# A change to a kernel

A Trainium2 kernel in Tile for eight cores. Each change is traced through the code before it is run; then its result is given, and at the end why.

## The inputs

From the reference program:

~~~python
kernel_name = 'mk_adaln_d1_jaxref_r2_a84835'
~~~

The reference program's inputs, by name, type and shape, before any split over the cores:

~~~text
L0_attn_x: bfloat16 [4, 2048, 512]
L0_attn_W_kv_down: bfloat16 [512, 128]
L0_attn_W_k_up: bfloat16 [128, 512]
L0_attn_W_v_up: bfloat16 [128, 512]
L0_attn_W_q: bfloat16 [512, 512]
L0_attn_W_q_rope: bfloat16 [512, 32]
L0_attn_W_k_rope: bfloat16 [128, 32]
L0_attn_W_o: bfloat16 [512, 512]
L0_ffn_W_r: bfloat16 [512, 512]
L0_ffn_W_k: bfloat16 [512, 512]
L0_ffn_W_v: bfloat16 [512, 512]
L0_ffn_mu_r: bfloat16 [512]
L0_ffn_mu_k: bfloat16 [512]
L0_c: bfloat16 [4, 512]
L0_wmod: bfloat16 [512, 3072]
~~~

## The kernel

This version passes the check below.

~~~python
import numpy as np
import concourse.bass as bass
from concourse import mybir
F32 = mybir.dt.float32
BF16 = mybir.dt.bfloat16
ACT = mybir.ActivationFunctionType
OP = mybir.AluOpType
T = 2048
D = 512
NH = 16
def input_shard_spec():
    return {
        "L0_attn_x": (("core_a", "core_b"), None, None),
        "L0_c": (("core_a", "core_b"), None),
    }
def _tables():
    inv = 1.0 / 10000.0 ** (np.arange(0, 32, 2, dtype=np.float32) / 32)
    fr = np.outer(np.arange(T, dtype=np.float32), inv.astype(np.float32)).astype(np.float32)
    cos, sin = np.cos(fr).T, np.sin(fr).T
    cs = np.concatenate([cos, cos, -sin, sin], axis=0).astype(np.float32)
    sel = np.zeros((2, 128, 2), np.float32)
    sel[0, :, 0] = 1.0
    sel[1, :, 1] = 1.0
    return np.ascontiguousarray(cs), sel
def kernel(tc, ins, outs):
    nc = tc.nc
    out = outs[0]
    x_d = ins["L0_attn_x"]
    cs_np, sel_np = _tables()
    cs_d = nc.inline_tensor(cs_np, name="rope_cs")
    sel_d = nc.inline_tensor(sel_np, name="half_sel")
    pid = nc.partition_id()
    half = pid % 2
    peer = pid + 1 - 2 * half
    offs = [512 * half, 512 * (3 - half), 512 * (1 - half), 1024 * (1 - half)]
    from contextlib import ExitStack
    with ExitStack() as st:
        E = st.enter_context
        cst = E(tc.tile_pool(name="cst", bufs=1))
        tmp = E(tc.tile_pool(name="tmp", bufs=2))
        ptp = E(tc.tile_pool(name="ptp", bufs=4))
        post = E(tc.tile_pool(name="post", bufs=1))
        ps_s = E(tc.tile_pool(name="ps_s", bufs=2, space=bass.MemoryType.PSUM))
        ps_a = E(tc.tile_pool(name="ps_a", bufs=1, space=bass.MemoryType.PSUM))
        ps_m = E(tc.tile_pool(name="ps_m", bufs=2, space=bass.MemoryType.PSUM))
        dr = E(tc.tile_pool(name="dr", bufs=1, space=bass.MemoryType.DRAM))
        cnt = [0]
        def mtile(shape, dt=F32):
            cnt[0] += 1
            return ps_m.tile(shape, dt, tag="m", name=f"m{cnt[0]}")
        x_own = cst.tile([128, 8, D], BF16, name="x_own")
        tabs = {}
        sel = cst.tile([128, 2], F32, name="sel")
        def xsrc(j):
            return x_d[0, bass.ds(offs[j], 512), :].rearrange("(t p) d -> p t d", p=128)
        nc.sync.dma_start(out=x_own[:, 0:4, :], in_=xsrc(0))
        cT = cst.tile([128, 4], BF16, name="cT")
        nc.scalar.dma_start(out=cT[:], in_=ins["L0_c"][:, :].rearrange("o (k p) -> p (o k)", p=128))
        wm_v = ins["L0_wmod"][:, :].rearrange("(k p) n -> p k n", p=128)
        def load_w(name, key, cols, eng):
            t = cst.tile([128, 4, cols], BF16, name=name)
            eng.dma_start(out=t[:], in_=ins[key][:, :].rearrange("(k p) n -> p k n", p=128))
            return t
        wms = {}
        def load_wm(n, eng):
            wms[n] = tmp.tile([128, 4, 512], BF16, tag="ld", name=f"wm{n}", bufs=4)
            eng.dma_start(out=wms[n][:], in_=wm_v[:, :, 512 * n:512 * (n + 1)])
        load_wm(0, nc.scalar)
        load_wm(1, nc.scalar)
        wkvd = load_w("wkvd", "L0_attn_W_kv_down", 128, nc.sync)
        wku = cst.tile([128, 512], BF16, name="wku")
        nc.sync.dma_start(out=wku[:], in_=ins["L0_attn_W_k_up"][:, :])
        wvu = cst.tile([128, 512], BF16, name="wvu")
        nc.sync.dma_start(out=wvu[:], in_=ins["L0_attn_W_v_up"][:, :])
        wkr = cst.tile([128, 64], BF16, name="wkr")
        nc.sync.dma_start(out=wkr[:, 0:32], in_=ins["L0_attn_W_k_rope"][:, :])
        wqr = cst.tile([128, 4, 64], BF16, name="wqr")
        nc.sync.dma_start(out=wqr[:, :, 0:32], in_=ins["L0_attn_W_q_rope"][:, :].rearrange("(k p) n -> p k n", p=128))
        wq = load_w("wq", "L0_attn_W_q", 512, nc.sync)
        nc.sync.dma_start(out=sel[:], in_=sel_d[bass.ds(half, 1), :, :].rearrange("o p n -> p (o n)"))
        def load_tab(j):
            tabs[j] = tmp.tile([64, 512], F32, tag="tab", name=f"tab{j}")
            nc.sync.dma_start(out=tabs[j][:], in_=cs_d[:, bass.ds(offs[j], 512)])
        load_tab(0)
        load_tab(1)
        nc.sync.dma_start(out=x_own[:, 4:8, :], in_=xsrc(1))
        xt = {0: x_own[:, 0:4, :], 1: x_own[:, 4:8, :]}
        wo = load_w("wo", "L0_attn_W_o", 512, nc.sync)
        muk = cst.tile([128, 4], BF16, name="muk")
        mur = cst.tile([128, 4], BF16, name="mur")
        nc.sync.dma_start(out=muk[:], in_=ins["L0_ffn_mu_k"][:].rearrange("(k p) -> p k", p=128))
        nc.sync.dma_start(out=mur[:], in_=ins["L0_ffn_mu_r"][:].rearrange("(k p) -> p k", p=128))
        ident = cst.tile([128, 128], BF16, name="ident")
        nc.gpsimd.memset(ident[:], 0.0)
        nc.gpsimd.affine_select(out=ident[:], in_=ident[:], compare_op=OP.not_equal, fill=1.0, base=0, pattern=[[-1, 128]], channel_multiplier=1)
        mhalf = cst.tile([128, 8], F32, name="mhalf")
        nc.gpsimd.memset(mhalf[:], -0.5)
        nc.vector.tensor_copy(wkr[:, 32:48], wkr[:, 16:32])
        nc.vector.tensor_copy(wkr[:, 48:64], wkr[:, 0:16])
        nc.vector.tensor_copy(wqr[:, :, 32:48], wqr[:, :, 16:32])
        nc.vector.tensor_copy(wqr[:, :, 48:64], wqr[:, :, 0:16])
        cth = cst.tile([128, 4], F32, name="cth")
        nc.scalar.activation(cth[:], cT[:], ACT.Tanh, scale=0.5)
        sT = cst.tile([128, 4], BF16, name="sT")
        ch = cst.tile([128, 4], F32, name="ch")
        nc.vector.tensor_scalar(ch[:], cT[:], 0.5, None, OP.mult)
        nc.vector.scalar_tensor_tensor(sT[:], cth[:], 1.0, ch[:], OP.add, OP.mult)
        sTb = cst.tile([128, 4, 128], BF16, name="sTb")
        nc.vector.tensor_copy(sTb[:], sT[:].unsqueeze(2).broadcast_to([128, 4, 128]))
        mods = cst.tile([128, 16], F32, name="mods")
        def colmods(n, dst0, plus):
            p = mtile([128, 4])
            for j in range(4):
                for k in range(4):
                    nc.tensor.matmul(p[:, j:j + 1], wms[n][:, k, 128 * j:128 * (j + 1)], sT[:, k:k + 1], start=(k == 0), stop=(k == 3))
            nc.vector.tensor_scalar(mods[:, dst0:dst0 + 4], p[:], plus, None, OP.add)
        colmods(0, 0, 0.0)
        colmods(1, 4, 1.0)
        gab = cst.tile([128, D], BF16, name="gab")
        gbb = cst.tile([128, D], BF16, name="gbb")
        wop = wo
        def gate_row(n, dst, k2):
            p = mtile([128, D])
            for k in range(4):
                nc.tensor.matmul(p[:], sTb[:, k, :], wms[n][:, k, :], start=(k == 0), stop=(k == 3))
            sg = post.tile([128, D], BF16, tag="d", name=f"sg{n}", bufs=2)
            nc.vector.tensor_scalar(sg[:], p[:], 0.0, 2.0, OP.is_ge, OP.mult)
            nc.vector.tensor_scalar(sg[:], sg[:], -1.0, None, OP.add)
            ab = post.tile([128, D], F32, tag="u", name=f"ab{n}")
            nc.vector.tensor_tensor(ab[:], p[:], sg[:], OP.mult)
            yield
            nc.vector.tensor_scalar(ab[:], ab[:], 0.25, k2, OP.max, OP.mult)
            nc.vector.tensor_tensor(dst[:], ab[:], sg[:], OP.mult)
            yield
        wT = {}
        def ffn_weight(name, key):
            nat = tmp.tile([128, 4, D], BF16, tag="ld", name=f"nat_{name}", bufs=4)
            nc.sync.dma_start(out=nat[:], in_=ins[key][:, :].rearrange("(k p) n -> p k n", p=128))
            t = cst.tile([128, 4, D], BF16, name=f"wT_{name}")
            wT[name] = t
            def step(c):
                def f():
                    p = mtile([128, 4, 128], BF16)
                    for k in range(4):
                        nc.tensor.transpose(p[:, k, :], nat[:, k, 128 * c:128 * (c + 1)], ident[:])
                    if name == "v":
                        nc.vector.tensor_tensor(t[:, c, :], p[:].rearrange("p a b -> p (a b)"), gbb[:], OP.mult)
                    else:
                        nc.vector.tensor_copy(t[:, c, :], p[:].rearrange("p a b -> p (a b)"))
                return f
            return [step(c) for c in range(4)]
        kp = cst.tile([128, 8, T], BF16, name="kp")
        qp = cst.tile([128, 8, 1024], BF16, name="qp")
        qf = qp
        vp = cst.tile([128, 16, NH, 33], BF16, name="vp")
        nc.gpsimd.memset(vp[:, :, :, 32:33], 1.0)
        ctx = [dict() for _ in range(4)]
        def evac(j, n, o, i):
            if j < 2 and n % 2 == 0:
                nc.scalar.copy(o, i)
            else:
                nc.vector.tensor_copy(o, i)
        def pro_h(j):
            x, cx = xt[j], ctx[j]
            mv = tmp.tile([128, 4, 2], F32, tag="mv", name=f"mv{j}")
            ve = tmp.tile([128, 4], F32, tag="ve", name=f"ve{j}")
            rs = tmp.tile([128, 4], F32, tag="rs", name=f"rs{j}")
            xn = tmp.tile([128, 4, D], BF16, tag="xn", name=f"xn{j}", bufs=1)
            for t in range(4):
                bs = tmp.tile([128, 6], F32, tag="bs", name=f"bs{j}_{t}")
                nc.vector.bn_stats(bs[:], x[:, t, :])
                nc.vector.bn_aggr(mv[:, t, :], bs[:])
                if t == 1 and j:
                    yield
            nc.vector.tensor_scalar(ve[:], mv[:, :, 1], 1e-5, None, OP.add)
            nc.gpsimd.tensor_tensor(rs[:], ve[:], mhalf[:, 0:4], OP.pow)
            yield
            for t in range(4):
                nc.vector.tensor_scalar(xn[:, t, :], x[:, t, :], mv[:, t, 0:1], rs[:, t:t + 1], OP.subtract, OP.mult)
            yield
            hT = tmp.tile([128, 4, 512], BF16, tag="hT", name=f"hT{j}")
            cx["hT"] = hT
            for c in range(4):
                p = mtile([128, 4, 128], BF16)
                for t in range(4):
                    nc.tensor.transpose(p[:, t, :], xn[:, t, 128 * c:128 * (c + 1)], ident[:])
                o = hT[:, c, :]
                i = p[:].rearrange("p a b -> p (a b)")
                if c % 2 == 0:
                    nc.scalar.activation(o, i, ACT.Identity, bias=mods[:, c:c + 1], scale=mods[:, 4 + c:5 + c])
                else:
                    nc.vector.tensor_scalar(o, i, mods[:, 4 + c:5 + c], mods[:, c:c + 1], OP.mult, OP.add)
                yield
            p = mtile([128, 512])
            for c in range(4):
                nc.tensor.matmul(p[:], wkvd[:, c, :], hT[:, c, :], start=(c == 0), stop=(c == 3))
            ck = tmp.tile([128, 512], BF16, tag="ck", name=f"ck{j}")
            nc.vector.tensor_copy(ck[:], p[:])
            cx["ck"] = ck
            yield
            incs[f"ck{j}"] = cc.remote_dma_broadcast_einops(gck[j], ck[:], remote_sem=cc.sems[10 + j], repeat="R p f -> S R p f")
        def pro_recv():
            for j in range(2):
                cc.wait_inc(cc.sems[10 + j], incs[f"ck{j}"], acquire=[gck[j]])
            for j, sl in ((3, 1 - half), (2, 0)):
                if j == 3:
                    load_tab(3)
                ck = tmp.tile([128, 512], BF16, tag="cko", name=f"ck{j}")
                src = gck_t[bass.ds(sl, 1), :, :, :] if j == 3 else gck_t[0:1, :, :, :]
                src = src.rearrange("a (b h) p f -> a b h p f", h=2)[:, bass.ds(pid // 2, 1), bass.ds(1 - half, 1)]
                nc.sync.dma_start(out=ck[:], in_=src.rearrange("a b h p f -> p (a b h f)"))
                ctx[j]["ck"] = ck
        def rope(which, j):
            cx, c0 = ctx[j], 512 * j
            p = mtile([128, 512])
            if which == "k":
                nc.tensor.matmul(p[0:64, :], wkr[:], cx["ck"][:], start=True, stop=True)
            else:
                for c in range(4):
                    nc.tensor.matmul(p[0:64, :], wqr[:, c, :], cx["hT"][:, c, :], start=(c == 0), stop=(c == 3))
            t1 = tmp.tile([32, 512], F32, tag="t1", name=f"t1{which}{j}", bufs=1)
            t2 = tmp.tile([32, 512], F32, tag="t2", name=f"t2{which}{j}", bufs=1)
            nc.vector.tensor_tensor(t1[:], p[0:32, :], tabs[j][0:32, :], OP.mult)
            nc.vector.tensor_tensor(t2[:], p[32:64, :], tabs[j][32:64, :], OP.mult)
            r = tmp.tile([32, 512], BF16, tag="rp", name=f"rp{which}{j}")
            nc.vector.tensor_tensor(r[:], t1[:], t2[:], OP.add)
            dst = kp if which == "k" else qp
            for a in (32, 96):
                nc.sync.dma_start(out=dst[a:a + 32, :, c0:c0 + 512], in_=r[:].unsqueeze(1).broadcast_to([32, 8, 512]))
        def up(which, j):
            cx, c0 = ctx[j], 512 * j
            u = tmp.tile([128, 4, 512], BF16, tag="up", name=f"up{which}{j}")
            for m in range(4):
                p = mtile([128, 512])
                if which == "k":
                    nc.tensor.matmul(p[:], wku[:, 128 * m:128 * (m + 1)], cx["ck"][:], start=True, stop=True)
                else:
                    for c in range(4):
                        nc.tensor.matmul(p[:], wq[:, c, 128 * m:128 * (m + 1)], cx["hT"][:, c, :], start=(c == 0), stop=(c == 3))
                evac(j, m, u[:, m, :], p[:])
                if m < 3:
                    yield
            dst = kp if which == "k" else qp
            for a in range(4):
                lo = 64 * (a % 2)
                nc.sync.dma_start(out=dst[lo:lo + 32, (a // 2)::2, c0:c0 + 512], in_=u[32 * a:32 * (a + 1), :, :])
            yield
        def pro_k(j):
            rope("k", j)
            yield
            yield from up("k", j)
        def pro_q(j):
            rope("q", j)
            yield
            yield from up("q", j)
        def pro_v(j):
            for t in range(4):
                p = mtile([128, 512])
                nc.tensor.matmul(p[:], ctx[j]["ck"][:, 128 * t:128 * (t + 1)], wvu[:], start=True, stop=True)
                evac(j, t, vp[:, 4 * j + t, :, 0:32], p[:].rearrange("p (h d) -> p h d", d=32))
                yield
        def s_qf(p):
            def f():
                t = tmp.tile([128, 512], BF16, tag="qft", name=f"qft{p}", bufs=1)
                nc.vector.tensor_scalar(t[:], qp[:, p, 512:1024], sel[:, 0:1], None, OP.mult)
                u = tmp.tile([128, 512], BF16, tag="qfu", name=f"qfu{p}", bufs=1)
                nc.vector.tensor_scalar(u[:], qp[:, p, 0:512], sel[:, 1:2], None, OP.mult)
                nc.vector.tensor_tensor(qf[:, p, 0:512], t[:], u[:], OP.add)
            return f
        olow = [cst.tile([128, NH, 33], F32, name=f"olow{i}") for i in range(4)]
        ohx = [cst.tile([128, NH, 33], F32, name=f"ohx{i}") for i in range(4)]
        def segment(kind, i, on_start=None, on_end=None):
            def setup():
                if on_start:
                    on_start()
                if kind == "L":
                    return qp[:, :, 128 * i:128 * (i + 1)]
                if kind == "F":
                    return qf[:, :, 128 * i:128 * (i + 1)]
                return qp[:, :, 512 + 128 * i:512 + 128 * (i + 1)]
            if kind == "L":
                kts, diag = [i] + list(range(i)), i
            elif kind == "F":
                kts, diag = [12, 13, 14, 15], -1
            else:
                kts, diag = [4 + i] + list(range(4, 4 + i)) + [0, 1, 2, 3, 8, 9, 10, 11], 4 + i
            blocks = [(p, kt) for p in range(8) for kt in kts]
            c = {"acc": None, "q": None}
            out_groups = []
            for g0 in range(0, len(blocks), 4):
                out_groups.append(group(kind, i, g0, blocks, diag, c, setup, on_end))
            return out_groups
        def group(kind, i, g0, blocks, diag, c, setup, on_end):
            grp = blocks[g0:g0 + 4]
            st = {}
            def score():
                if g0 == 0:
                    c["q"] = setup()
                q = c["q"]
                s = ps_s.tile([128, 2, 512], F32, tag="s", name=f"s{kind}{i}_{g0}")
                for b, (p, kt) in enumerate(grp):
                    for h in range(2):
                        nc.tensor.matmul(
                            s[:, h, 128 * b:128 * (b + 1)],
                            kp[64 * h:64 * (h + 1), p, 128 * kt:128 * (kt + 1)],
                            q[64 * h:64 * (h + 1), p, :],
                            start=True, stop=True,
                        )
                pt = ptp.tile([128, 2, 512], BF16, tag="pt", name=f"pt{kind}{i}_{g0}")
                nc.scalar.activation(pt[:], s[:], ACT.Exp, scale=0.125)
                for b, (p, kt) in enumerate(grp):
                    if kt == diag:
                        a = pt[:, :, 128 * b:128 * (b + 1)]
                        nc.gpsimd.affine_select(out=a, in_=a, compare_op=OP.is_ge, fill=0.0, base=0, pattern=[[0, 2], [1, 128]], channel_multiplier=-1)
                st["pt"] = pt
            def pv():
                pt = st["pt"]
                total = 4 * (len(blocks) // 8) * 2
                for b, (p, kt) in enumerate(grp):
                    n = g0 + b
                    part = p // 4
                    if n % (len(blocks) // 2) == 0:
                        c["acc"] = [ps_a.tile([128, 512], F32, tag=f"acc{r}", name=f"acc{kind}{i}_{part}_{r}") for r in range(2)]
                        c["n"] = 0
                    acc = c["acc"]
                    for h in range(2):
                        hd = 2 * p + h
                        for r in range(2):
                            nc.tensor.matmul(
                                acc[r][:, 33 * (hd - 8 * part):33 * (hd - 8 * part + 1)],
                                pt[64 * r:64 * (r + 1), h, 128 * b:128 * (b + 1)], vp[64 * r:64 * (r + 1), kt, hd, :],
                                start=(c["n"] == 0), stop=(c["n"] == total - 1), skip_group_check=True,
                            )
                        c["n"] += 1
                    if c["n"] == total:
                        finish_half(kind, i, part, acc)
                if g0 + 4 >= len(blocks) and on_end:
                    on_end()
            return score, pv
        def finish_half(kind, i, part, acc):
            a0, a1 = (acc[r][:, 0:264].rearrange("p (h d) -> p h d", d=33) for r in range(2))
            lo, hx = olow[i][:, 8 * part:8 * part + 8, :], ohx[i][:, 8 * part:8 * part + 8, :]
            if kind == "L":
                nc.vector.tensor_copy(lo, a0)
                nc.vector.tensor_tensor(lo, a1, lo, OP.add)
            elif kind == "F":
                nc.vector.tensor_copy(hx, a0)
                nc.vector.tensor_tensor(hx, a1, hx, OP.add)
                nc.vector.scalar_tensor_tensor(lo, hx, sel[:, 1:2], lo, OP.mult, OP.add)
            else:
                nc.vector.scalar_tensor_tensor(hx, hx, sel[:, 0:1], a0, OP.mult, OP.add)
                nc.vector.tensor_tensor(hx, a1, hx, OP.add)
        h2 = [cst.tile([128, 4, 513], BF16, name=f"h2_{s}") for s in range(2)]
        x2s = [x_own[:, r, :] for r in range(8)]
        def post_attn(hi, i):
            o = ohx[i] if hi else olow[i]
            r = 4 * hi + i
            c = {}
            rc = post.tile([128, NH, 1], F32, tag="rc", name=f"rc{r}")
            nc.vector.reciprocal(rc[:], o[:, :, 32:33])
            an = post.tile([128, NH, 32], BF16, tag="an", bufs=2, name=f"an{r}")
            nc.vector.tensor_tensor(an[:], o[:, :, 0:32], rc[:].broadcast_to([128, NH, 32]), OP.mult)
            yield
            p = mtile([128, 4, 128], BF16)
            anf = an[:].rearrange("p h d -> p (h d)")
            for k in range(4):
                nc.tensor.transpose(p[:, k, :], anf[:, 128 * k:128 * (k + 1)], ident[:])
            aT = post.tile([128, 4, 128], BF16, tag="aT", bufs=2, name=f"aT{r}")
            nc.vector.tensor_copy(aT[:], p[:])
            yield
            p = mtile([128, D])
            for k in range(4):
                nc.tensor.matmul(p[:], aT[:, k, :], wop[:, k, :], start=(k == 0), stop=(k == 3))
            x2 = x2s[r]
            nc.vector.tensor_tensor(x2, p[:], x2, OP.add)
            bs = post.tile([128, 6], F32, tag="bs2", bufs=2, name=f"bs2{r}")
            nc.vector.bn_stats(bs[:], x2)
            mv = post.tile([128, 2], F32, tag="mv2", bufs=3, name=f"mv2{r}")
            nc.vector.bn_aggr(mv[:], bs[:])
            ve = post.tile([128, 1], F32, tag="ve2", bufs=2, name=f"ve2{r}")
            nc.vector.tensor_scalar(ve[:], mv[:, 1:2], 1e-5, None, OP.add)
            rs = post.tile([128, 1], F32, tag="rs2", bufs=3, name=f"rs2{r}")
            nc.gpsimd.tensor_tensor(rs[:], ve[:], mhalf[:, 0:1], OP.pow)
            yield
            xn = post.tile([128, D], BF16, tag="xn2", bufs=2, name=f"xn2{r}")
            nc.vector.tensor_scalar(xn[:], x2, mv[:, 0:1], rs[:], OP.subtract, OP.mult)
            yield
            p = mtile([128, 4, 128], BF16)
            for k in range(4):
                nc.tensor.transpose(p[:, k, :], xn[:, 128 * k:128 * (k + 1)], ident[:])
            for k in range(4):
                nc.vector.tensor_scalar(h2[hi][:, k, 1 + 128 * i:1 + 128 * (i + 1)], p[:, k, :], mods[:, 12 + k:13 + k], mods[:, 8 + k:9 + k], OP.mult, OP.add)
            yield
        gath = [dr.tile([8, 128, D], BF16, name=f"gath{r}") for r in range(8)]
        def post_ffn(hi, i):
            r = 4 * hi + i
            c = {}
            cur = h2[hi][:, :, 1 + 128 * i:1 + 128 * (i + 1)]
            prv = h2[hi][:, :, 128 * i:128 * (i + 1)]
            d = post.tile([128, 4, 128], BF16, tag="d", bufs=2, name=f"d{r}")
            nc.gpsimd.tensor_tensor(d[:], cur, prv, OP.subtract)
            yield
            for nm, mu in (("k", muf[:, 0:4]), ("r", muf[:, 4:8])):
                xk = post.tile([128, 4, 128], BF16, tag="x" + nm, bufs=2, name=f"x{nm}{r}")
                for k in range(4):
                    nc.vector.scalar_tensor_tensor(xk[:, k, :], d[:, k, :], mu[:, k:k + 1], prv[:, k, :], OP.mult, OP.add)
                c[nm] = xk
                yield
            p = mtile([128, 4, 128])
            for m in range(4):
                for k in range(4):
                    nc.tensor.matmul(p[:, m, :], wT["k"][:, k, 128 * m:128 * (m + 1)], c["k"][:, k, :], start=(k == 0), stop=(k == 3))
            rl = post.tile([128, 4, 128], BF16, tag="rl", name=f"rl{r}")
            nc.vector.tensor_scalar(rl[:], p[:], 0.0, None, OP.max)
            ka = post.tile([128, 4, 128], BF16, tag="ka", bufs=2, name=f"ka{r}")
            nc.vector.tensor_tensor(ka[:], rl[:], rl[:], OP.mult)
            yield
            p = mtile([128, D])
            for k in range(4):
                nc.tensor.matmul(p[:], c["r"][:, k, :], wT["r"][:, k, :], start=(k == 0), stop=(k == 3))
            th = post.tile([128, D], BF16, tag="th", bufs=2, name=f"th{r}")
            nc.scalar.activation(th[:], p[:], ACT.Tanh, scale=0.5)
            yield
            p = mtile([128, D])
            for k in range(4):
                nc.tensor.matmul(p[:], ka[:, k, :], wT["v"][:, k, :], start=(k == 0), stop=(k == 3))
            u = post.tile([128, D], F32, tag="u", name=f"u{r}")
            nc.vector.scalar_tensor_tensor(u[:], th[:], 1.0, p[:], OP.add, OP.mult)
            ob = post.tile([128, D], BF16, tag="ob", name=f"ob{r}", bufs=3)
            nc.vector.tensor_tensor(ob[:], u[:], x2s[r], OP.add)
            yield
            send(r, ob)
        gck_t = dr.tile([2, 8, 128, 512], BF16, name="gck")
        gck = [gck_t[0], gck_t[1]]
        halo_l = cst.tile([128, 8, 4], BF16, name="halo_l")
        halo_h = cst.tile([128, 8, 4], BF16, name="halo_h")
        cc = E(tc.collective(replica_groups=[list(range(8))], shared_outs=[g[:] for g in gath] + [halo_l[:], halo_h[:], gck_t[:]], sems=12))
        incs = {}
        def send(r, ob):
            incs[r] = cc.remote_dma_broadcast_einops(gath[r][:], ob[:], remote_sem=cc.sems[r], repeat="R p f -> S R p f")
        def store(hi, i):
            def f():
                r = 4 * hi + i
                cc.wait_inc(cc.sems[r], incs[r], acquire=[gath[r][:]])
                g = gath[r][:].rearrange("(b h) p f -> h b p f", h=2)
                for hf in range(2):
                    t0 = (512 * (3 - hf) if hi else 512 * hf) + 128 * i
                    nc.sync.dma_start(out=out[:, t0:t0 + 128, :], in_=g[hf])
            return f
        muf = cst.tile([128, 8], F32, name="muf")
        nc.vector.tensor_copy(muf[:, 0:4], muk[:])
        nc.vector.tensor_copy(muf[:, 4:8], mur[:])
        def run(*gens):
            for g in gens:
                for _ in g:
                    pass
        run(pro_h(0), pro_k(0), pro_q(0), pro_v(0))
        for n in (2, 3, 4, 5):
            load_wm(n, nc.sync)
        def g_mods():
            yield from gate_row(2, gab, 1.0)
            for k in range(4):
                nc.vector.tensor_tensor(wo[:, k, :], wo[:, k, :], gab[:], OP.mult)
                if k % 2:
                    yield
            colmods(3, 8, 0.0)
            yield
            colmods(4, 12, 1.0)
            yield
            yield from gate_row(5, gbb, 0.5)
        hsem = {}
        def halo_send(hi):
            def f():
                hs = post.tile([128, 4], BF16, tag="hs", name=f"hs{hi}")
                nc.vector.tensor_copy(hs[:].unsqueeze(2), h2[hi][:, :, 512:513])
                with_halo[hi] = cc2.remote_dma_broadcast_einops(
                    (halo_l, halo_h)[hi][:], hs[:], remote_sem=cc2.sems[8 + hi], repeat="R p c -> S p R c")
            return f
        def halo_recv(hi):
            def f():
                hb = (halo_l, halo_h)[hi]
                cc2.wait_inc(cc2.sems[8 + hi], with_halo[hi], acquire=[hb[:]])
                pr = post.tile([128, 4], BF16, tag="pr", name=f"pr{hi}")
                nc.sync.dma_start(out=pr[:], in_=hb[:].rearrange("p (b h) c -> p b h c", h=2)[:, bass.ds(pid // 2, 1), bass.ds(1 - half, 1), :].rearrange("p b h c -> p (b h c)"))
                col = h2[hi][:, :, 0:1]
                if hi == 0:
                    nc.vector.tensor_scalar(col, pr[:].unsqueeze(2), sel[:, 1:2], None, OP.mult)
                else:
                    t = post.tile([128, 4, 1], F32, tag="prt", name="prt")
                    nc.vector.tensor_scalar(t[:], pr[:].unsqueeze(2), sel[:, 0:1], None, OP.mult)
                    nc.vector.scalar_tensor_tensor(col, h2[0][:, :, 512:513], sel[:, 1:2], t[:], OP.mult, OP.add)
            return f
        with_halo = {}
        cc2 = cc
        active, waiting = [], []
        WIDTH = [2]
        def add(*gens):
            waiting.extend(gens)
        def seq(*parts):
            for p in parts:
                if callable(p):
                    p()
                    yield
                elif isinstance(p, int):
                    for _ in range(p):
                        yield
                else:
                    yield from p
        def stage():
            while len(active) < WIDTH[0] and waiting:
                active.append(waiting.pop(0))
            while active:
                g = active.pop(0)
                try:
                    next(g)
                except StopIteration:
                    if waiting:
                        active.append(waiting.pop(0))
                    continue
                active.append(g)
                return True
            return False
        def drain():
            while stage():
                pass
        def steps(fs):
            for f in fs:
                f()
                yield
        def ffn_w(name, key):
            yield from steps(ffn_weight(name, key))
        def f_start():
            drain()
            for p in range(8):
                s_qf(p)()
            load_tab(2)
            add(up("k", 1), pro_v(1), pro_k(2), pro_v(2))
            add(g_mods())
            for nm, key in (("k", "L0_ffn_W_k"), ("r", "L0_ffn_W_r"), ("v", "L0_ffn_W_v")):
                add(ffn_w(nm, key))
        def low_done():
            add(seq(post_attn(0, 3), halo_send(0), 2), post_attn(0, 0), post_attn(0, 1), seq(post_attn(0, 2), halo_recv(0)))
            add(post_ffn(0, 1), post_ffn(0, 2), post_ffn(0, 0), post_ffn(0, 3))
        def h3_done():
            add(seq(post_attn(1, 3), halo_send(1), 2), seq(store(0, 1), store(0, 2)))
        def h0_done():
            add(seq(post_attn(1, 0), halo_recv(1), store(0, 0), store(0, 3), post_ffn(1, 0)))
        def h1_done():
            add(seq(post_attn(1, 1), post_ffn(1, 1), store(1, 0)))
        groups = []
        for i in (3, 0, 1, 2):
            groups += segment("L", i)
        for i in (3, 0, 1, 2):
            groups += segment("F", i, on_start=f_start if i == 3 else None, on_end=low_done if i == 2 else None)
        hend = {3: h3_done, 0: h0_done, 1: h1_done}
        for i in (3, 0, 1, 2):
            groups += segment("H", i, on_start=drain if i == 3 else None, on_end=hend.get(i))
        add(pro_h(1))
        add(seq(10, lambda: rope("k", 1), pro_q(1)))
        add(seq(pro_recv, 2, pro_k(3), pro_v(3)))
        DEPTH = 2
        E(tc.manual_schedule(engines={mybir.EngineType.PE, mybir.EngineType.Activation, mybir.EngineType.DVE, mybir.EngineType.Pool, mybir.EngineType.SP}))
        credit = 0.0
        for n, (score, pv) in enumerate(groups):
            score()
            credit += 2 if n < 20 else 1.5
            while credit >= 1:
                stage()
                credit -= 1
            if n >= DEPTH:
                groups[n - DEPTH][1]()
        for n in range(len(groups) - DEPTH, len(groups)):
            groups[n][1]()
        add(post_attn(1, 2))
        drain()
        add(post_ffn(1, 2), post_ffn(1, 3))
        drain()
        for i in range(1, 4):
            store(1, i)()
~~~

## The check

Each version is built for the chip and then run in the instruction-level simulator with its race detector on. The run must end, and the outputs must be finite and agree with the reference within bounds. A version can fail by a data race, a semaphore race, a deadlock, NaN or inf, wrong values, a read of memory that it has not written, or a refusal by the build. The simulator fills memory that was never written with NaN and refuses most reads of bytes that still belong to an earlier tile. Tile gives a tile its slot at its first write; tiles of one tag take their slots in the order in which the code first writes them, while other ready work may be reordered; a deadlock over slots is found when the kernel is built. The race detector takes semaphore waits and drains, with what follows from them, as order. Queue order serves between TensorE's matmuls and transposes, except in the row-tile case below; on another engine it does not order a compute instruction's write after an earlier compute instruction's read, whatever the distance. It also counts as data races, when nothing orders them, two engines on one PSUM bank and 32-partition quadrant, reads included; two matmuls from different row tiles of one tiling mode into one bank and quadrant; and two Pool instructions in which different Q7 cores both read or both write the same 16 partitions, the cores being counted from each operand's start partition. A wait on an engine's compute instruction covers its earlier compute instructions. Most reads of SBUF or PSUM bytes last written under another tensor's name are refused, padding included.

## Change 1, to the kernel above

~~~diff
--- before.py
+++ after.py
@@ -114,6 +114,11 @@
                 for k in range(4):
                     nc.tensor.matmul(p[:, j:j + 1], wms[n][:, k, 128 * j:128 * (j + 1)], sT[:, k:k + 1], start=(k == 0), stop=(k == 3))
             nc.vector.tensor_scalar(mods[:, dst0:dst0 + 4], p[:], plus, None, OP.add)
+        wz = ptp.tile([128, 512], BF16, tag="pt", name="wz")
+        nc.vector.memset(wz[:], 0.0)
+        wp = mtile([128, 512])
+        for _ in range(20):
+            nc.tensor.matmul(wp[:], wz[:, 0:128], wz[:], start=True, stop=True)
         colmods(0, 0, 0.0)
         colmods(1, 4, 1.0)
         gab = cst.tile([128, D], BF16, name="gab")
@@ -154,6 +159,12 @@
         qf = qp
         vp = cst.tile([128, 16, NH, 33], BF16, name="vp")
         nc.gpsimd.memset(vp[:, :, :, 32:33], 1.0)
+        done = set()
+        def need(*tags):
+            while not all(t in done for t in tags):
+                yield "W"
+        def mark(tag):
+            done.add(tag)
         ctx = [dict() for _ in range(4)]
         def evac(j, n, o, i):
             if j < 2 and n % 2 == 0:
@@ -197,7 +208,9 @@
             ck = tmp.tile([128, 512], BF16, tag="ck", name=f"ck{j}")
             nc.vector.tensor_copy(ck[:], p[:])
             cx["ck"] = ck
-            yield
+            mark(("ck", j))
+            yield
+            mark(("cks", j))
             incs[f"ck{j}"] = cc.remote_dma_broadcast_einops(gck[j], ck[:], remote_sem=cc.sems[10 + j], repeat="R p f -> S R p f")
         def pro_recv():
             for j in range(2):
@@ -352,14 +365,14 @@
                 nc.vector.tensor_tensor(hx, a1, hx, OP.add)
         h2 = [cst.tile([128, 4, 513], BF16, name=f"h2_{s}") for s in range(2)]
         x2s = [x_own[:, r, :] for r in range(8)]
-        def post_attn(hi, i):
+        def post_attn(hi, i, tail=False):
             o = ohx[i] if hi else olow[i]
             r = 4 * hi + i
             c = {}
             rc = post.tile([128, NH, 1], F32, tag="rc", name=f"rc{r}")
             nc.vector.reciprocal(rc[:], o[:, :, 32:33])
             an = post.tile([128, NH, 32], BF16, tag="an", bufs=2, name=f"an{r}")
-            nc.vector.tensor_tensor(an[:], o[:, :, 0:32], rc[:].broadcast_to([128, NH, 32]), OP.mult)
+            (nc.vector if tail else nc.gpsimd).tensor_tensor(an[:], o[:, :, 0:32], rc[:].broadcast_to([128, NH, 32]), OP.mult)
             yield
             p = mtile([128, 4, 128], BF16)
             anf = an[:].rearrange("p h d -> p (h d)")
@@ -390,6 +403,7 @@
                 nc.tensor.transpose(p[:, k, :], xn[:, 128 * k:128 * (k + 1)], ident[:])
             for k in range(4):
                 nc.vector.tensor_scalar(h2[hi][:, k, 1 + 128 * i:1 + 128 * (i + 1)], p[:, k, :], mods[:, 12 + k:13 + k], mods[:, 8 + k:9 + k], OP.mult, OP.add)
+            mark(("a", hi, i))
             yield
         gath = [dr.tile([8, 128, D], BF16, name=f"gath{r}") for r in range(8)]
         def post_ffn(hi, i):
@@ -397,6 +411,7 @@
             c = {}
             cur = h2[hi][:, :, 1 + 128 * i:1 + 128 * (i + 1)]
             prv = h2[hi][:, :, 128 * i:128 * (i + 1)]
+            yield from need(("a", hi, i), ("a", hi, i - 1) if i else ("halo", hi))
             d = post.tile([128, 4, 128], BF16, tag="d", bufs=2, name=f"d{r}")
             nc.gpsimd.tensor_tensor(d[:], cur, prv, OP.subtract)
             yield
@@ -410,14 +425,16 @@
             for m in range(4):
                 for k in range(4):
                     nc.tensor.matmul(p[:, m, :], wT["k"][:, k, 128 * m:128 * (m + 1)], c["k"][:, k, :], start=(k == 0), stop=(k == 3))
+            yield
             rl = post.tile([128, 4, 128], BF16, tag="rl", name=f"rl{r}")
-            nc.vector.tensor_scalar(rl[:], p[:], 0.0, None, OP.max)
+            nc.scalar.activation(rl[:], p[:], ACT.Relu)
             ka = post.tile([128, 4, 128], BF16, tag="ka", bufs=2, name=f"ka{r}")
             nc.vector.tensor_tensor(ka[:], rl[:], rl[:], OP.mult)
             yield
             p = mtile([128, D])
             for k in range(4):
                 nc.tensor.matmul(p[:], c["r"][:, k, :], wT["r"][:, k, :], start=(k == 0), stop=(k == 3))
+            yield
             th = post.tile([128, D], BF16, tag="th", bufs=2, name=f"th{r}")
             nc.scalar.activation(th[:], p[:], ACT.Tanh, scale=0.5)
             yield
@@ -430,6 +447,7 @@
             nc.vector.tensor_tensor(ob[:], u[:], x2s[r], OP.add)
             yield
             send(r, ob)
+            mark(("s", r))
         gck_t = dr.tile([2, 8, 128, 512], BF16, name="gck")
         gck = [gck_t[0], gck_t[1]]
         halo_l = cst.tile([128, 8, 4], BF16, name="halo_l")
@@ -459,41 +477,50 @@
             load_wm(n, nc.sync)
         def g_mods():
             yield from gate_row(2, gab, 1.0)
+            mark("mk")
             for k in range(4):
                 nc.vector.tensor_tensor(wo[:, k, :], wo[:, k, :], gab[:], OP.mult)
                 if k % 2:
                     yield
             colmods(3, 8, 0.0)
+            mark("mr")
             yield
             colmods(4, 12, 1.0)
             yield
             yield from gate_row(5, gbb, 0.5)
+            mark("mv")
         hsem = {}
-        def halo_send(hi):
-            def f():
-                hs = post.tile([128, 4], BF16, tag="hs", name=f"hs{hi}")
-                nc.vector.tensor_copy(hs[:].unsqueeze(2), h2[hi][:, :, 512:513])
-                with_halo[hi] = cc2.remote_dma_broadcast_einops(
-                    (halo_l, halo_h)[hi][:], hs[:], remote_sem=cc2.sems[8 + hi], repeat="R p c -> S p R c")
-            return f
-        def halo_recv(hi):
-            def f():
-                hb = (halo_l, halo_h)[hi]
-                cc2.wait_inc(cc2.sems[8 + hi], with_halo[hi], acquire=[hb[:]])
-                pr = post.tile([128, 4], BF16, tag="pr", name=f"pr{hi}")
-                nc.sync.dma_start(out=pr[:], in_=hb[:].rearrange("p (b h) c -> p b h c", h=2)[:, bass.ds(pid // 2, 1), bass.ds(1 - half, 1), :].rearrange("p b h c -> p (b h c)"))
-                col = h2[hi][:, :, 0:1]
-                if hi == 0:
-                    nc.vector.tensor_scalar(col, pr[:].unsqueeze(2), sel[:, 1:2], None, OP.mult)
-                else:
-                    t = post.tile([128, 4, 1], F32, tag="prt", name="prt")
-                    nc.vector.tensor_scalar(t[:], pr[:].unsqueeze(2), sel[:, 0:1], None, OP.mult)
-                    nc.vector.scalar_tensor_tensor(col, h2[0][:, :, 512:513], sel[:, 1:2], t[:], OP.mult, OP.add)
-            return f
-        with_halo = {}
-        cc2 = cc
+        def halo(hi):
+            yield from need(("a", hi, 3))
+            hs = post.tile([128, 4], BF16, tag="hs", name=f"hs{hi}")
+            nc.vector.tensor_copy(hs[:].unsqueeze(2), h2[hi][:, :, 512:513])
+            yield
+            hb = (halo_l, halo_h)[hi]
+            n = cc.remote_dma_broadcast_einops(hb[:], hs[:], remote_sem=cc.sems[8 + hi], repeat="R p c -> S p R c")
+            for _ in range(8):
+                yield
+            cc.wait_inc(cc.sems[8 + hi], n, acquire=[hb[:]])
+            pr = post.tile([128, 4], BF16, tag="pr", name=f"pr{hi}")
+            nc.sync.dma_start(out=pr[:], in_=hb[:].rearrange("p (b h) c -> p b h c", h=2)[:, bass.ds(pid // 2, 1), bass.ds(1 - half, 1), :].rearrange("p b h c -> p (b h c)"))
+            for _ in range(5):
+                yield
+            col = h2[hi][:, :, 0:1]
+            if hi == 0:
+                nc.vector.tensor_scalar(col, pr[:].unsqueeze(2), sel[:, 1:2], None, OP.mult)
+            else:
+                t = post.tile([128, 4, 1], F32, tag="prt", name="prt")
+                nc.vector.tensor_scalar(t[:], pr[:].unsqueeze(2), sel[:, 0:1], None, OP.mult)
+                nc.vector.scalar_tensor_tensor(col, h2[0][:, :, 512:513], sel[:, 1:2], t[:], OP.mult, OP.add)
+            mark(("halo", hi))
+            yield
+        def stores(hi, i):
+            yield from need(("s", 4 * hi + i))
+            for _ in range(10):
+                yield
+            store(hi, i)()
+            yield
         active, waiting = [], []
-        WIDTH = [2]
+        WIDTH = [4]
         def add(*gens):
             waiting.extend(gens)
         def seq(*parts):
@@ -507,27 +534,30 @@
                 else:
                     yield from p
         def stage():
-            while len(active) < WIDTH[0] and waiting:
-                active.append(waiting.pop(0))
-            while active:
+            for _ in range(64):
+                while len(active) < WIDTH[0] and waiting:
+                    active.append(waiting.pop(0))
+                if not active:
+                    return False
                 g = active.pop(0)
                 try:
-                    next(g)
+                    r = next(g)
                 except StopIteration:
-                    if waiting:
-                        active.append(waiting.pop(0))
                     continue
                 active.append(g)
-                return True
+                if r != "W":
+                    return True
             return False
         def drain():
             while stage():
                 pass
+            assert not active and not waiting
         def steps(fs):
             for f in fs:
                 f()
                 yield
         def ffn_w(name, key):
+            yield from need("m" + name)
             yield from steps(ffn_weight(name, key))
         def f_start():
             drain()
@@ -539,14 +569,15 @@
             for nm, key in (("k", "L0_ffn_W_k"), ("r", "L0_ffn_W_r"), ("v", "L0_ffn_W_v")):
                 add(ffn_w(nm, key))
         def low_done():
-            add(seq(post_attn(0, 3), halo_send(0), 2), post_attn(0, 0), post_attn(0, 1), seq(post_attn(0, 2), halo_recv(0)))
+            add(post_attn(0, 3), post_attn(0, 0), halo(0), post_attn(0, 1), post_attn(0, 2))
             add(post_ffn(0, 1), post_ffn(0, 2), post_ffn(0, 0), post_ffn(0, 3))
+            add(*[stores(0, i) for i in (1, 2, 0, 3)])
         def h3_done():
-            add(seq(post_attn(1, 3), halo_send(1), 2), seq(store(0, 1), store(0, 2)))
+            add(post_attn(1, 3), halo(1))
         def h0_done():
-            add(seq(post_attn(1, 0), halo_recv(1), store(0, 0), store(0, 3), post_ffn(1, 0)))
+            add(post_attn(1, 0), post_ffn(1, 0), stores(1, 0))
         def h1_done():
-            add(seq(post_attn(1, 1), post_ffn(1, 1), store(1, 0)))
+            add(post_attn(1, 1), post_ffn(1, 1), stores(1, 1))
         groups = []
         for i in (3, 0, 1, 2):
             groups += segment("L", i)
@@ -556,14 +587,14 @@
         for i in (3, 0, 1, 2):
             groups += segment("H", i, on_start=drain if i == 3 else None, on_end=hend.get(i))
         add(pro_h(1))
-        add(seq(10, lambda: rope("k", 1), pro_q(1)))
-        add(seq(pro_recv, 2, pro_k(3), pro_v(3)))
+        add(seq(need(("ck", 1)), lambda: rope("k", 1), pro_q(1)))
+        add(seq(need(("cks", 1)), 6, pro_recv, 2, pro_k(3), pro_v(3)))
         DEPTH = 2
         E(tc.manual_schedule(engines={mybir.EngineType.PE, mybir.EngineType.Activation, mybir.EngineType.DVE, mybir.EngineType.Pool, mybir.EngineType.SP}))
         credit = 0.0
         for n, (score, pv) in enumerate(groups):
             score()
-            credit += 2 if n < 20 else 1.5
+            credit += 2 if n < 20 or n >= 52 else 1.5
             while credit >= 1:
                 stage()
                 credit -= 1
@@ -571,9 +602,9 @@
                 groups[n - DEPTH][1]()
         for n in range(len(groups) - DEPTH, len(groups)):
             groups[n][1]()
-        add(post_attn(1, 2))
+        add(post_attn(1, 2, True))
         drain()
         add(post_ffn(1, 2), post_ffn(1, 3))
         drain()
-        for i in range(1, 4):
+        for i in range(2, 4):
             store(1, i)()
~~~

### Trace

1. Hunks in order.
 - Warm-up: `wz` (ptp, tag `pt`), `wp` (tag `m`), 20 matmuls.
 - `done`, `need`, `mark`: Python-side scheduling only.
 - `pro_h`: marks `ck` and `cks` before the send.
 - `post_attn`: `an` moves from DVE to Pool unless `tail`; mark `("a", hi, i)`.
 - `post_ffn`: a `need`; yields that hold PSUM `p` over a step; `rl` by ACT Relu; mark `("s", r)`.
 - `g_mods`: marks `mk`, `mr`, `mv`. `halo_send`/`halo_recv` become the generator `halo`; new `stores`.
 - WIDTH 2 to 4; `stage` skips "W"; `drain` asserts; adds reordered; credit 2 from n=52; last store loop is 2..3.

2. Warm-up. `nc.vector.memset(wz[:], 0.0)` writes all of [128,512] before the matmuls read it. `wp` is 512 fp32, one bank, each matmul start and stop. Nobody reads `wp`. The next `m` tile in that slot is also written by PE, so queue order serves. Could a smaller `pt` tile leave foreign bytes to be read? Each group has 4 blocks (block counts are multiples of 8), so the Exp writes the full 2x512 before any read. No fault here.

3. Pool `an`. Operands are `olow`/`ohx` (fp32 SBUF), `rc` (SBUF, broadcast) and a bf16 SBUF output. The Trainium skill bars GpSimd from PSUM only; none is used. All Pool operands here start at partition 0, so each 16-partition block stays with one core. `low_done` runs after `finish_half` of F, i=2, so `olow` is final; each `h*_done` likewise follows its `ohx`.

4. Marks in the L phase. Three generators fit WIDTH 4. `rope("k", 1)` waits for `ck`, which is set after `cx["ck"] = ck`. `mark(("cks", j))` stands before the send, but no yield lies between, so `incs["ck1"]` exists when `pro_recv` runs 6 steps later. Tag `up` has 2 slots: q1 and k3 may be open together, no third. `load_tab(3)` takes tab0's slot, finished in the first `run`; `load_tab(2)` follows the drain in `f_start`.

5. F phase. Tag `ld`, 4 slots: wm0..wm3 in 0..3, wm4 and wm5 in 0 and 1. nat_k needs wm2's slot: `mk` is set after `gate_row(2)`. nat_r needs wm3's: `mr` follows `colmods(3)`. nat_v needs wm4's and reads `gbb`: `mv` follows `gate_row(5)`. The order k, r, v is held by the marks. The H start calls `drain` in score 52, before `low_done` in pv 51 (run at n=53), so `wT`, `wo` and `mods` are written before post work.

6. Can the wider WIDTH make a slot deadlock in `post_attn`? Credit is whole, so from n=54 two stages run per group. Active is [pa3, pa0, halo0, pa1] with halo waiting. Step 1: t1 pa3, t2 pa0, t3 pa1. `an` has 2 slots, so Pool at t3 waits for the transposes of pa3 at t4. t3 and t4 lie in the same group, n=55. PE before t4 has score 55, whose `affine_select` is already ahead on Pool. No path from t4 back to Pool after t3.

7. `aT`, also 2 slots: the third copy (t6) waits for pa3's matmul at t7. That matmul takes the `m` slot of pa0's transpose (t5), evacuated on DVE ahead of the blocked copy. PE between holds pv 54 and score 57, with no DVE need from after t6. `xn2`, 2 slots: the third write (t12) waits for the transposes at t13; between lie pv 57 and score 60. The acc slots are handed over only at pv 64, so no DVE wait comes in. `mv2` and `rs2` have 3 slots. `rc` and `ve2` are consumed on Pool in the same step. All three waits resolve.

8. Does a `p` held over a yield exhaust `m` (2 slots)? A third allocation before the ACT read, with both slots held for ACT, could set PE waiting on ACT, behind an Exp whose score follows on PE. Trace: pf1.4 at t28 holds; pa2.5 at t30 uses the other slot and empties it; pf1.5 at t31 reads. pf1.6 at t34, read t37, with no `m` write between. pf2.4 t42, read t44. pf3.4 t54, read t57. pf3.6 t60, read t64. pf0.4 t67 holds, pf3.8 t68 uses the other, pf0.5 t71 reads.

9. Upper half: h3_done comes after t48, h0_done after t84, h1_done after t124. pa13 runs about t99 to t111, halo1 t114 to t143, pa10 t118 to t127, pa11 up to t138, pf11 starts near t140, pf10 near t144. pf11 leads by about two steps; they may hold two `p` at once (pf11.6, pf10.4), but the others active are stores, which use no PSUM. The loop has 164 stages, so pf10 and pf11 are past their holds before pa12 is added. The final pair pf12, pf13 holds exactly two; `d`, `xk`, `xr`, `ka` and `th` have 2 each. `u` and `rl` live in one step. No third claimant occurs.

10. Generator starvation: each `need` names work placed earlier in the list (halo0 after pa3, pf2 after pa2, stores after pf). An active waiter therefore has its producer active or finished, and the assert in `drain` holds. 64 tries exceed four active entries.

11. Halo. Column 512 is written before `("a", hi, 3)`. The wait on `cc.sems[8 + hi]` follows the send in each core's program; then `pr`, then column 0, then the mark. pf(hi,0) reads column 0 only after that mark; pf(hi,i) has both blocks marked. For hi=1, `h2[0]` column 512 is long written. Receive buffers and semaphores keep one use each.

12. Relu on ACT reads PSUM fp32 and writes bf16 SBUF, which the Trainium skill's PSUM page allows; its ScalarE page has Relu in every table set. Stores: r 0..3 and (1,0), (1,1) by generators, (1,2), (1,3) at the end; each once, each after its `send`.

13. Weighing: no certain or possible fault was met. The riskiest new access is the third `an`/`aT`/`xn2` write under width 4, closed by the next step's transposes or matmul, which precede any dependent work on PE. The builder's handling of `remote_dma` engines is not printed. The forecast is a pass.

Verdict before the run: it passes the check (chance of passing: 80 in 100).

### Result

The version passed the check.

## Why change 1 passed

A near version deadlocked:

~~~text
concourse.bass_interp.DeadlockException: Deadlock detected!
Tile nat_r_1644 (needed by I-1645, InstDMACopy from kernel.py::143) is waiting for a slot of tag 'ld' of pool 'tmp' (bufs=4); all of that tag's slots are held by nat_k_1608, wm3_407, wm4_409, wm5_411.
If the tiles on a line above must be live at the same time, raise bufs= for their tag or give some of them another tag.
Core 0, ins I-1648, InstMatmult from kernel.py::150 deadlocked waiting for instruction I-1645, InstDMACopy from kernel.py::143 to complete in instruction I-1648
[cut]
~~~

From that version to this one:

~~~diff
--- before.py
+++ after.py
@@ -478,4 +478,5 @@
         def g_mods():
             yield from gate_row(2, gab, 1.0)
+            mark("mk")
             for k in range(4):
                 nc.vector.tensor_tensor(wo[:, k, :], wo[:, k, :], gab[:], OP.mult)
@@ -483,8 +484,10 @@
                     yield
             colmods(3, 8, 0.0)
+            mark("mr")
             yield
             colmods(4, 12, 1.0)
             yield
             yield from gate_row(5, gbb, 0.5)
+            mark("mv")
         hsem = {}
         def halo(hi):
@@ -555,4 +558,5 @@
                 yield
         def ffn_w(name, key):
+            yield from need("m" + name)
             yield from steps(ffn_weight(name, key))
         def f_start():
~~~

The easiest break was tag `ld`: four slots serve `wm0`..`wm5` and then `nat_k`, `nat_r`, `nat_v`. `wm4` and `wm5` reuse the first two slots, so `nat_k` needs the slot of `wm2` and `nat_r` that of `wm3`.

With WIDTH 4, `g_mods` and the three `ffn_w` generators can take turns side by side. Without the gate, the near version issued the `nat_r` load and its transposes before `colmods(3, 8, 0.0)`. Its message fits: `nat_r_1644` waits while `nat_k_1608`, `wm3_407`, `wm4_409`, `wm5_411` hold the slots, and I-1648, an InstMatmult, waits for the load I-1645. By the turns in the code, `g_mods` has taken one turn when the ungated `ffn_w` for `nat_r` takes its first, and `colmods(3, 8, 0.0)` comes only on the fifth turn of `g_mods`. So the matmuls that free `wm3` stand behind I-1648 on PE; the message is cut before it names that pair.

Here `yield from need("m" + name)` holds `nat_r` until `mark("mr")`, after `colmods(3, 8, 0.0)`; `mk` follows `gate_row(2, gab, 1.0)`; `mv` follows `gate_row(5, gbb, 0.5)`, which also writes the `gbb` that `nat_v`'s steps read.

The earlier kernel had WIDTH 2: even if `g_mods` and the first `ffn_w` start together, `g_mods` reaches `colmods(3, 8, 0.0)` on its fifth turn, before the second `ffn_w` enters. The rule comes from the code and the message: a slot is freed only after its tile's last access, here its last reader, which must not be issued behind the new tile's reader on PE.

On a chip. No chip run of this version is shown, and a pass in the simulator leaves that open.

The trace in hindsight. Step 5 decided it: it gives `nat_k` the slot of `wm2` and `nat_r` that of `wm3`, and closes both with `mk` and `mr`. The near version's held tiles agree. Recounted: H starts at group 52 (20 L and 32 F groups), 84 H groups make 136; `h3_done`, `h0_done`, `h1_done` come after t48, t84, t124; the loop has 164 stages from n=54. The turns of step 8 come out as written, and step 9's approximate ones within a step or two. Step 13 ranks the third `an`/`aT`/`xn2` write as riskiest; the near run failed at `ld` instead. The pass settles the slot waits of steps 6 to 8 for the build. Step 13's unprinted `remote_dma` handling stays outside the trace.

To carry over. When more generators may interleave on an in-order PE, check for each tag with few slots that the last reader of the old tile is issued before any PE instruction that needs the new one, and find the gate that forces this.
